# DLRM tower kernel: PSUM ring order, tile-1 transpose placement and the last step's MLP schedule rearranged

A Trainium2 kernel in raw Bass, reviewed for correctness before it was run.

## The reference

~~~python
import numpy as np
import jax
import jax.numpy as jnp
def _softmax(x, axis=-1):
    return jax.nn.softmax(x, axis=axis)
def _gelu(x):
    return jax.nn.gelu(x, approximate=True)
def _silu(x):
    return jax.nn.silu(x)
def _sigmoid(x):
    return jax.nn.sigmoid(x)
def _layernorm(x, axis=-1, eps=1e-05):
    m = jnp.mean(x, axis=axis, keepdims=True)
    v = jnp.var(x, axis=axis, keepdims=True)
    return (x - m) / jnp.sqrt(v + eps)
def _scatter_add(tgt, idx, src, axis=0):
    return tgt.at[idx].add(src)
def _segment_sum(src, seg, n):
    return jax.ops.segment_sum(src, seg, n)
kernel_name = 'mk_dlrm_tower_d1_rec_r8_1f0086'
def setup_inputs(seed: int=0):
    np.random.seed(seed)
    _w = jnp.asarray
    def _rec_inputs():
        import jax
        import jax.numpy as jnp
        _tk = jax.random.key(seed)
        ids = jnp.stack([jax.random.randint(jax.random.fold_in(_tk, 200 + f), (2048,), 0, v, jnp.int32) for f, v in enumerate([1000, 1250, 1250, 1250, 1250, 1250, 12500, 1250, 12500, 12500, 125000, 12500, 1250, 1250, 1250, 12500, 1250, 12500, 12500, 1250, 1000, 1000, 12500, 1250, 1250, 1000])], axis=1)
        tbl_0 = 0.05 * jax.random.normal(jax.random.fold_in(_tk, 500 + 0), (1000, 128), jnp.float32)
        tbl_1 = 0.05 * jax.random.normal(jax.random.fold_in(_tk, 500 + 1), (1250, 128), jnp.float32)
        tbl_2 = 0.05 * jax.random.normal(jax.random.fold_in(_tk, 500 + 2), (1250, 128), jnp.float32)
        tbl_3 = 0.05 * jax.random.normal(jax.random.fold_in(_tk, 500 + 3), (1250, 128), jnp.float32)
        tbl_4 = 0.05 * jax.random.normal(jax.random.fold_in(_tk, 500 + 4), (1250, 128), jnp.float32)
        tbl_5 = 0.05 * jax.random.normal(jax.random.fold_in(_tk, 500 + 5), (1250, 128), jnp.float32)
        tbl_6 = 0.05 * jax.random.normal(jax.random.fold_in(_tk, 500 + 6), (12500, 128), jnp.float32)
        tbl_7 = 0.05 * jax.random.normal(jax.random.fold_in(_tk, 500 + 7), (1250, 128), jnp.float32)
        tbl_8 = 0.05 * jax.random.normal(jax.random.fold_in(_tk, 500 + 8), (12500, 128), jnp.float32)
        tbl_9 = 0.05 * jax.random.normal(jax.random.fold_in(_tk, 500 + 9), (12500, 128), jnp.float32)
        tbl_10 = 0.05 * jax.random.normal(jax.random.fold_in(_tk, 500 + 10), (125000, 128), jnp.float32)
        tbl_11 = 0.05 * jax.random.normal(jax.random.fold_in(_tk, 500 + 11), (12500, 128), jnp.float32)
        tbl_12 = 0.05 * jax.random.normal(jax.random.fold_in(_tk, 500 + 12), (1250, 128), jnp.float32)
        tbl_13 = 0.05 * jax.random.normal(jax.random.fold_in(_tk, 500 + 13), (1250, 128), jnp.float32)
        tbl_14 = 0.05 * jax.random.normal(jax.random.fold_in(_tk, 500 + 14), (1250, 128), jnp.float32)
        tbl_15 = 0.05 * jax.random.normal(jax.random.fold_in(_tk, 500 + 15), (12500, 128), jnp.float32)
        tbl_16 = 0.05 * jax.random.normal(jax.random.fold_in(_tk, 500 + 16), (1250, 128), jnp.float32)
        tbl_17 = 0.05 * jax.random.normal(jax.random.fold_in(_tk, 500 + 17), (12500, 128), jnp.float32)
        tbl_18 = 0.05 * jax.random.normal(jax.random.fold_in(_tk, 500 + 18), (12500, 128), jnp.float32)
        tbl_19 = 0.05 * jax.random.normal(jax.random.fold_in(_tk, 500 + 19), (1250, 128), jnp.float32)
        tbl_20 = 0.05 * jax.random.normal(jax.random.fold_in(_tk, 500 + 20), (1000, 128), jnp.float32)
        tbl_21 = 0.05 * jax.random.normal(jax.random.fold_in(_tk, 500 + 21), (1000, 128), jnp.float32)
        tbl_22 = 0.05 * jax.random.normal(jax.random.fold_in(_tk, 500 + 22), (12500, 128), jnp.float32)
        tbl_23 = 0.05 * jax.random.normal(jax.random.fold_in(_tk, 500 + 23), (1250, 128), jnp.float32)
        tbl_24 = 0.05 * jax.random.normal(jax.random.fold_in(_tk, 500 + 24), (1250, 128), jnp.float32)
        tbl_25 = 0.05 * jax.random.normal(jax.random.fold_in(_tk, 500 + 25), (1000, 128), jnp.float32)
        _rk = jax.random.fold_in(_tk, 7)
        r_bottom_output = -0.000520686 + 1.00062 * jax.random.normal(jax.random.fold_in(_rk, 101), (2048, 128), jnp.float32)
        W_top1 = 0.0456912 * jax.random.normal(jax.random.fold_in(_tk, 801), (479, 512), jnp.float32)
        W_top2 = 0.0441942 * jax.random.normal(jax.random.fold_in(_tk, 802), (512, 256), jnp.float32)
        W_top3 = 0.0625 * jax.random.normal(jax.random.fold_in(_tk, 803), (256, 1), jnp.float32)
        b_top1 = jnp.zeros((512,), jnp.float32)
        b_top2 = jnp.zeros((256,), jnp.float32)
        return (r_bottom_output, ids, tbl_0, tbl_1, tbl_2, tbl_3, tbl_4, tbl_5, tbl_6, tbl_7, tbl_8, tbl_9, tbl_10, tbl_11, tbl_12, tbl_13, tbl_14, tbl_15, tbl_16, tbl_17, tbl_18, tbl_19, tbl_20, tbl_21, tbl_22, tbl_23, tbl_24, tbl_25, W_top1, b_top1, W_top2, b_top2, W_top3)
    r_bottom_output, ids, tbl_0, tbl_1, tbl_2, tbl_3, tbl_4, tbl_5, tbl_6, tbl_7, tbl_8, tbl_9, tbl_10, tbl_11, tbl_12, tbl_13, tbl_14, tbl_15, tbl_16, tbl_17, tbl_18, tbl_19, tbl_20, tbl_21, tbl_22, tbl_23, tbl_24, tbl_25, W_top1, b_top1, W_top2, b_top2, W_top3 = _rec_inputs()
    def _L0_rec_setup():
        import jax, jax.numpy as jnp
        import numpy as np
        NUM_FEATURES = 27
        _TRIU_I, _TRIU_J = np.triu_indices(NUM_FEATURES, k=1)
        key = jax.random.key(seed)
        k1, k2 = jax.random.split(key)
        bottom_output = jax.random.normal(k1, (2048, 128), dtype=jnp.float32)
        embeddings = jax.random.normal(k2, (2048, 26, 128), dtype=jnp.float32)
        return {'bottom_output': bottom_output, 'embeddings': embeddings}
    _L0_rec_all = _L0_rec_setup()
    _L0_rec_in = {k: v for k, v in _L0_rec_all.items() if k in ()}
    del _L0_rec_all
    return {'r_bottom_output': r_bottom_output, 'ids': ids, 'tbl_0': tbl_0, 'tbl_1': tbl_1, 'tbl_2': tbl_2, 'tbl_3': tbl_3, 'tbl_4': tbl_4, 'tbl_5': tbl_5, 'tbl_6': tbl_6, 'tbl_7': tbl_7, 'tbl_8': tbl_8, 'tbl_9': tbl_9, 'tbl_10': tbl_10, 'tbl_11': tbl_11, 'tbl_12': tbl_12, 'tbl_13': tbl_13, 'tbl_14': tbl_14, 'tbl_15': tbl_15, 'tbl_16': tbl_16, 'tbl_17': tbl_17, 'tbl_18': tbl_18, 'tbl_19': tbl_19, 'tbl_20': tbl_20, 'tbl_21': tbl_21, 'tbl_22': tbl_22, 'tbl_23': tbl_23, 'tbl_24': tbl_24, 'tbl_25': tbl_25, 'W_top1': W_top1, 'b_top1': b_top1, 'W_top2': W_top2, 'b_top2': b_top2, 'W_top3': W_top3}
def reference(r_bottom_output, ids, tbl_0, tbl_1, tbl_2, tbl_3, tbl_4, tbl_5, tbl_6, tbl_7, tbl_8, tbl_9, tbl_10, tbl_11, tbl_12, tbl_13, tbl_14, tbl_15, tbl_16, tbl_17, tbl_18, tbl_19, tbl_20, tbl_21, tbl_22, tbl_23, tbl_24, tbl_25, W_top1, b_top1, W_top2, b_top2, W_top3):
    import jax
    import jax.numpy as jnp
    def _L0_rec_ref(bottom_output, embeddings):
        import jax, jax.numpy as jnp
        import numpy as np
        NUM_FEATURES = 27
        _TRIU_I, _TRIU_J = np.triu_indices(NUM_FEATURES, k=1)
        all_emb = jnp.concatenate([bottom_output[:, None, :], embeddings], axis=1)
        gram = jnp.einsum('bfd,bgd->bfg', all_emb, all_emb)
        return gram[:, _TRIU_I, _TRIU_J]
    e = jnp.stack([tbl_0[ids[:, 0]], tbl_1[ids[:, 1]], tbl_2[ids[:, 2]], tbl_3[ids[:, 3]], tbl_4[ids[:, 4]], tbl_5[ids[:, 5]], tbl_6[ids[:, 6]], tbl_7[ids[:, 7]], tbl_8[ids[:, 8]], tbl_9[ids[:, 9]], tbl_10[ids[:, 10]], tbl_11[ids[:, 11]], tbl_12[ids[:, 12]], tbl_13[ids[:, 13]], tbl_14[ids[:, 14]], tbl_15[ids[:, 15]], tbl_16[ids[:, 16]], tbl_17[ids[:, 17]], tbl_18[ids[:, 18]], tbl_19[ids[:, 19]], tbl_20[ids[:, 20]], tbl_21[ids[:, 21]], tbl_22[ids[:, 22]], tbl_23[ids[:, 23]], tbl_24[ids[:, 24]], tbl_25[ids[:, 25]]], axis=1)
    z = _L0_rec_ref(r_bottom_output, e)
    z = z.reshape(z.shape[0], -1)
    h = jnp.concatenate([z, r_bottom_output], axis=1)
    h = jnp.maximum(h @ W_top1 + b_top1, 0.0)
    h = jnp.maximum(h @ W_top2 + b_top2, 0.0)
    y = h @ W_top3
    return y
_drawn_inputs = setup_inputs
def setup_inputs(seed=0):
    import zlib
    import numpy as np
    out = dict(_drawn_inputs(seed))
    spreads = {'b_top1': (0.0, 0.1), 'b_top2': (0.0, 0.1)}
    factors = {}
    for name, (base, spread) in spreads.items():
        noise = np.random.default_rng([zlib.crc32(name.encode()), seed]).standard_normal(out[name].shape)
        drawn = base * np.exp(spread * noise) if base else spread * noise
        out[name] = jnp.asarray(drawn.astype(out[name].dtype))
    for name, factor in factors.items():
        out[name] = (out[name] * factor).astype(out[name].dtype)
    return out
~~~

## The kernel before

This version passed the check below.

~~~python
import concourse.bass as bass
from concourse import mybir
from contextlib import ExitStack
BATCH = 2048
D = 128
N_TABLES = 26
N_FEAT = N_TABLES + 1
P = 128
TILES = BATCH // P
PAIR = 2
STEPS = TILES // PAIR
MB = PAIR * P
ROWS_PER_BLOCK = 125
ONE_HOT = {1: 1250, 2: 1250, 3: 1250, 0: 1000, 20: 1000, 21: 1000, 25: 1000}
OH = list(ONE_HOT)
OH_BLOCKS = [ONE_HOT[f] // ROWS_PER_BLOCK for f in OH]
MAX_BLOCKS = max(OH_BLOCKS)
OH_AT = [sum(OH_BLOCKS[:m]) for m in range(len(OH))]
STAGES = 4
BLOCK_KINDS = sorted(set(OH_BLOCKS))
GATHERED = [f for f in range(N_TABLES) if f not in ONE_HOT]
SLOTS = [-1] + GATHERED + OH
N_ROWS = 1 + len(GATHERED)
GROUP = 4
GROUPS = -(-N_ROWS // GROUP)
FPAD = 28
QUAD = 32
HALF = N_FEAT // 2
ROWS_PER_K = 9
KT = N_FEAT // ROWS_PER_K
KP = ROWS_PER_K * HALF
TROW = N_FEAT + HALF
H1, H2 = 512, 256
NT1, NT2 = H1 // P, H2 // P
AHEAD = [("A", m) for m in range(4)]
READ_AFTER = {1: [4], 3: [5], 4: [6]}
RING_T0 = [e for j in range(GROUPS) for e in [("T", 0, j)] + [("A", m) for m in READ_AFTER.get(j, [])]]
EARLY_T1 = GROUPS
RING = (RING_T0 + [("T", 1, j) for j in range(EARLY_T1)] + [("P", 0)]
        + [("T", 1, j) for j in range(EARLY_T1, GROUPS)] + AHEAD[:1] + [("P", 1)] + AHEAD[1:])
ENTRIES = len(RING)
BANKS = 4
BANK = [i % BANKS for i in range(ENTRIES)]
if ENTRIES % BANKS == 1:
    BANK[-1] = 1
PASSES = STEPS + 1
assert ENTRIES == PAIR * GROUPS + PAIR + len(OH)
def group_features(j):
    return range(j * GROUP, min((j + 1) * GROUP, N_ROWS))
def group_gathers(j):
    return [f for f in group_features(j) if f > 0]
def bank_of(entry):
    return BANK[RING.index(entry)]
def filled(step, entry, last=False):
    if last and entry == ("P", 1):
        return filled(step, entry) - 1
    if isinstance(step, int) and step == 0 and entry in AHEAD:
        return AHEAD.index(entry) + 1
    body = step - 1 if entry in AHEAD else step
    return len(AHEAD) + ENTRIES * body + RING.index(entry) + 1
def freed(body, entry):
    i = RING.index(entry)
    same = [k for k in range(ENTRIES) if BANK[k] == BANK[i]]
    if i > same[0]:
        before = same[same.index(i) - 1]
    elif isinstance(body, int) and body == 0:
        return max([n + 1 for n, e in enumerate(AHEAD) if bank_of(e) == BANK[i]], default=0)
    else:
        before = same[-1] - ENTRIES
    return len(AHEAD) + ENTRIES * body + before + 1
def dlrm_tower(nc, bottom, ids, oh_ids, tables, oh_tables, row_ids, w1_pairs, w1_bottom, b1, w2, b2, w3, y):
    fp32, fp32r = mybir.dt.float32, mybir.dt.float32r
    ACT = mybir.ActivationFunctionType
    ALU = mybir.AluOpType
    ctx = ExitStack()
    with ctx:
        def sb(name, shape, dt=fp32):
            return ctx.enter_context(nc.sbuf_tensor(name, shape, dt))
        def ps(name, shape):
            return ctx.enter_context(nc.psum_tensor(name, shape, fp32))
        def sem(name):
            return ctx.enter_context(nc.semaphore(name))
        NG = len(GATHERED)
        ids_sb = sb("ids_sb", [P, PAIR, NG], mybir.dt.uint32)
        emb = sb("emb", [P, PAIR, N_ROWS, D])
        embT = sb("embT", [D, PAIR, P, FPAD])
        gramT = sb("gramT", [P, PAIR, N_FEAT + 1, TROW])
        pairs = sb("pairs", [P, PAIR, KT * KP])
        pairsT = sb("pairsT", [KP, KT, PAIR, P])
        w1z_sb = sb("w1z_sb", [KP, KT, H1])
        w1b_sb = sb("w1b_sb", [D, H1])
        w2_sb = sb("w2_sb", [P, NT1, H2])
        w3_sb = sb("w3_sb", [P, NT2])
        b1_sb = sb("b1_sb", [P, NT1])
        b2_sb = sb("b2_sb", [P, NT2])
        h1_sb = sb("h1_sb", [P, NT1, MB])
        h2_sb = sb("h2_sb", [P, NT2, MB])
        y_cols = sb("y_cols", [P, TILES])
        y_rows = sb("y_rows", [TILES, P])
        ident = sb("ident", [P, P])
        oh_ids_sb = sb("oh_ids_sb", [ROWS_PER_BLOCK, len(OH), MB], mybir.dt.int32)
        row_ids_sb = sb("row_ids_sb", [ROWS_PER_BLOCK, len(BLOCK_KINDS), MAX_BLOCKS])
        staged = [sb(f"staged{i}", [ROWS_PER_BLOCK, MAX_BLOCKS, D]) for i in range(STAGES)]
        table_hi = sb("table_hi", [ROWS_PER_BLOCK, sum(OH_BLOCKS), D], fp32r)
        table_lo = sb("table_lo", [ROWS_PER_BLOCK, sum(OH_BLOCKS), D], fp32r)
        onehot = [sb(f"onehot{i}", [ROWS_PER_BLOCK, MAX_BLOCKS, MB], fp32r) for i in range(2)]
        ring = [ps(f"ring{i}", [P, GROUP, P]) for i in range(BANKS)]
        gram_ps = ps("gram_ps", [P, QUAD, QUAD])
        mlp_ps = [ps(f"mlp_ps{i}", [P, 512]) for i in range(2)]
        s_ids = [sem(f"ids_loaded_{s}") for s in range(PAIR)]
        s_bot = [sem(f"bottom_loaded_{s}") for s in range(PAIR)]
        s_const = sem("row_ids_loaded")
        s_oh_ids = [sem(f"one_hot_ids_loaded_{m}") for m in range(len(OH))]
        s_tab = [sem(f"table_staged_{i}") for i in range(STAGES)]
        s_w = sem("weights_loaded")
        s_id0 = sem("ident_zeroed")
        s_ident = sem("ident_ready")
        s_gz = sem("gram_psum_zeroed")
        s_emb = [[sem(f"gathered_{s}_{j}") for j in range(GROUPS)] for s in range(PAIR)]
        s_hi = sem("table_hi_ready")
        s_lo = sem("table_lo_ready")
        s_oh = sem("onehot_ready")
        s_fill = sem("ring_filled")
        s_free = sem("ring_copied_out")
        s_gram = sem("gram_done")
        s_gT = sem("gram_transposed")
        s_wrap = sem("gram_wrapped")
        s_pack = sem("pairs_packed")
        s_m1 = sem("h1_products")
        s_h1 = sem("h1_ready")
        s_m2 = sem("h2_products")
        s_h2 = sem("h2_ready")
        s_m3 = sem("y_product")
        s_y = sem("y_ready")
        s_yT = sem("y_transposed")
        s_rows = sem("y_rows_ready")
        s_out = sem("y_stored")
        def nth(step, m):
            return len(OH) * step + m + 1
        block = ctx.enter_context(nc.Block())
        @block.sync
        def _(sp):
            def load_tile(step, slot):
                t = step * PAIR + slot
                sp.dma_start(ids_sb[:, slot, :], ids[:, bass.ds(t, 1), :].rearrange("p t f -> p (t f)")).then_inc(s_ids[slot], 16)
                sp.dma_start(emb[:, slot, 0, :], bottom[bass.ds(t * P, P), :]).then_inc(s_bot[slot], 16)
            def load_oh_ids(step, m):
                sp.dma_start(oh_ids_sb[:, m, :], oh_ids[bass.ds(step, 1), m, :].to_broadcast([ROWS_PER_BLOCK, MB])).then_inc(s_oh_ids[m], 16)
            def reload_oh_ids(step, m):
                sp.wait_ge(s_oh, nth(step - 1, m))
                load_oh_ids(step, m)
            load_tile(0, 0)
            sp.dma_start(row_ids_sb[:, :, :], row_ids).then_inc(s_const, 16)
            for m, n in enumerate(OH_BLOCKS):
                load_oh_ids(0, m)
                if m >= STAGES:
                    sp.wait_ge(s_hi, m - STAGES + 1)
                    sp.wait_ge(s_lo, m - STAGES + 1)
                sp.dma_start(staged[m % STAGES][:, 0:n, :], oh_tables[m].rearrange("(p n) d -> p n d", n=n)).then_inc(s_tab[m % STAGES], 16)
                if m == 0:
                    load_tile(0, 1)
            sp.dma_start(w1z_sb[:, :, :], w1_pairs.rearrange("(k p) n -> p k n", p=KP)).then_inc(s_w, 16)
            sp.dma_start(w1b_sb[:, :], w1_bottom).then_inc(s_w, 16)
            sp.dma_start(w2_sb[:, :, :], w2.rearrange("(k p) n -> p k n", p=P)).then_inc(s_w, 16)
            sp.dma_start(w3_sb[:, :], w3).then_inc(s_w, 16)
            sp.dma_start(b1_sb[:, :], b1).then_inc(s_w, 16)
            sp.dma_start(b2_sb[:, :], b2).then_inc(s_w, 16)
            def loads_of(step):
                for m in range(len(AHEAD) + 1, len(OH)):
                    reload_oh_ids(step, m)
                for slot in range(PAIR):
                    sp.wait_ge(s_fill, filled(step - 1, ("T", slot, GROUPS - 1)))
                    load_tile(step, slot)
            for m in range(len(AHEAD) + 1):
                reload_oh_ids(1, m)
            with sp.Fori(1, STEPS - 1) as step:
                loads_of(step)
                for m in range(len(AHEAD) + 1):
                    reload_oh_ids(step + 1, m)
            loads_of(STEPS - 1)
            sp.wait_ge(s_rows, 1)
            sp.dma_start(y.rearrange("(t p) o -> t (p o)", p=P), y_rows[:, :]).then_inc(s_out, 16)
            sp.wait_ge(s_out, 16)
        @block.gpsimd
        def _(pool):
            pool.memset(ident[:, :], 0.0).then_inc(s_id0, 1)
            pool.wait_ge(s_id0, 1)
            pool.affine_select(out=ident[:, :], in_=ident[:, :], compare_op=ALU.not_equal, fill=1.0,
                               base=0, pattern=[[-1, P]], channel_multiplier=1).then_inc(s_ident, 1)
            def gather(step, slot, wait):
                pool.wait_ge(s_ids[slot], 16 * (step + 1))
                for j in range(GROUPS):
                    if wait:
                        pool.wait_ge(s_fill, filled(step - 1, ("T", slot, j)))
                        pool.nop(nofuse=True)
                    for f in group_gathers(j):
                        pool.indirect_dma_start(
                            out=emb[:, slot, f, :], out_offset=None, in_=tables[f - 1],
                            in_offset=bass.IndirectOffsetOnAxis(ap=ids_sb[:, slot, f - 1:f], axis=0),
                        ).then_inc(s_emb[slot][j], 16)
            for slot in range(PAIR):
                gather(0, slot, False)
            with pool.Fori(1, STEPS) as step:
                for slot in range(PAIR):
                    gather(step, slot, True)
        @block.tensor
        def _(pe):
            def wait_bank(body, entry):
                n = freed(body, entry)
                if not (isinstance(n, int) and n == 0):
                    pe.wait_ge(s_free, n)
            def read_table(step, body, m, first=False):
                entry = ("A", m)
                pe.wait_ge(s_oh, nth(step, m))
                if first:
                    pe.wait_ge(s_lo, m + 1)
                    pe.wait_ge(s_hi, m + 1)
                if body is not None:
                    wait_bank(body, entry)
                out = ring[bank_of(entry)][:, 0:PAIR, :].rearrange("p s b -> p (s b)")
                n = OH_BLOCKS[m]
                for b in range(n):
                    for part in (table_hi, table_lo):
                        last = pe.matmul(out, part[:, OH_AT[m] + b, :], onehot[m % 2][:, b, :],
                                         start=(b == 0 and part is table_hi), stop=(b == n - 1 and part is table_lo))
                last.then_inc(s_fill, 1)
            def transpose_group(step, slot, j, first):
                entry = ("T", slot, j)
                if j == 0:
                    pe.wait_ge(s_bot[slot], 16 * (step + 1))
                pe.wait_ge(s_emb[slot][j], 16 * len(group_gathers(j)) * (step + 1))
                wait_bank(step, entry)
                for i, f in enumerate(group_features(j)):
                    last = pe.transpose(ring[bank_of(entry)][:, i, :], emb[:, slot, f, :], ident[:, :])
                last.then_inc(s_fill, 1)
            def gram(step, slot, first):
                pe.wait_ge(s_free, filled(step, RING_T0[-1] if slot == 0 else ("T", 1, GROUPS - 1)))
                if first and slot == 0:
                    pe.wait_ge(s_gz, 1)
                else:
                    pe.wait_ge(s_gT, step * PAIR + slot)
                for q in range(QUAD):
                    for s in range(P // QUAD):
                        e = embT[:, slot, s * QUAD + q, 0:N_FEAT]
                        last = pe.matmul(gram_ps[s * QUAD:s * QUAD + N_FEAT, q, 0:N_FEAT], e, e,
                                         start=True, stop=True)
                last.then_inc(s_gram, 1)
            def transpose_pairs(step, slot):
                entry = ("P", slot)
                pe.wait_ge(s_pack, step * PAIR + slot + 1)
                wait_bank(step, entry)
                for k in range(KT):
                    last = pe.transpose(ring[bank_of(entry)][0:KP, k, :], pairs[:, slot, k * KP:(k + 1) * KP], ident[:, :])
                last.then_inc(s_fill, 1)
            def h1_products(p, n, tiles, pairs_in=None):
                if n >= 2:
                    pe.wait_ge(s_h1, p * NT1 + n - 1)
                out = mlp_ps[n % 2][:, 0:P * len(tiles)]
                at = slice(tiles[0], tiles[-1] + 1)
                pe.matmul(out, w1b_sb[:, n * P:(n + 1) * P], embT[:, at, :, 0], start=True, stop=False)
                if n == 0:
                    pe.wait_ge(s_free, pairs_in)
                for k in range(KT):
                    last = pe.matmul(out, w1z_sb[:, k, n * P:(n + 1) * P],
                                     pairsT[:, k, at, :].rearrange("p s b -> p (s b)"), start=False, stop=(k == KT - 1))
                last.then_inc(s_m1, 1)
            def h2_products(p, n, tiles):
                for k in range(NT1):
                    if n == 0 and k == 0:
                        pe.wait_ge(s_h1, (p + 1) * NT1 - 1)
                    if n == 0 and k == NT1 - 1:
                        pe.wait_ge(s_h1, (p + 1) * NT1)
                    last = pe.matmul(mlp_ps[n][:, 0:P * len(tiles)], w2_sb[:, k, n * P:(n + 1) * P],
                                     h1_sb[:, k, 0:P * len(tiles)], start=(k == 0), stop=(k == NT1 - 1))
                last.then_inc(s_m2, 1)
            def y_product(p, tiles):
                pe.wait_ge(s_h2, (p + 1) * NT2)
                for i in range(len(tiles)):
                    for k in range(NT2):
                        last = pe.matmul(mlp_ps[0][:, i:i + 1], h2_sb[:, k, i * P:(i + 1) * P], w3_sb[:, k:k + 1],
                                         start=(k == 0), stop=(k == NT2 - 1))
                last.then_inc(s_m3, 1)
            both = [0, 1]
            def first_tile(step, first, last):
                for entry in RING_T0:
                    if entry[0] == "T":
                        transpose_group(step, 0, entry[2], first)
                    else:
                        read_table(step, step, entry[1], first)
                if not first:
                    h2_products(step - 1, 0, both)
                gram(step, 0, first)
            def step_of(step, first):
                first_tile(step, first, False)
                for j in range(EARLY_T1):
                    transpose_group(step, 1, j, first)
                if not first:
                    h2_products(step - 1, 1, both)
                transpose_pairs(step, 0)
                for j in range(EARLY_T1, GROUPS):
                    transpose_group(step, 1, j, first)
                gram(step, 1, first)
                read_table(step + 1, step, 0)
                transpose_pairs(step, 1)
                if not first:
                    y_product(step - 1, both)
                read_table(step + 1, step, 1)
                if first:
                    pe.wait_ge(s_w, 16 * 6)
                else:
                    pe.wait_ge(s_y, step)
                h1_products(step, 0, both, filled(step, ("P", 1)))
                h1_products(step, 1, both)
                read_table(step + 1, step, 2)
                h1_products(step, 2, both)
                h1_products(step, 3, both)
                read_table(step + 1, step, 3)
            def last_step(step):
                first_tile(step, False, True)
                for j in range(EARLY_T1):
                    transpose_group(step, 1, j, False)
                h2_products(step - 1, 1, both)
                transpose_pairs(step, 0)
                y_product(step - 1, both)
                pe.wait_ge(s_y, step)
                for n in range(NT1):
                    h1_products(step, n, [0], filled(step, ("P", 0)))
                for j in range(EARLY_T1, GROUPS):
                    transpose_group(step, 1, j, False)
                h2_products(step, 0, [0])
                gram(step, 1, False)
                h2_products(step, 1, [0])
                y_product(step, [0])
                transpose_pairs(step, 1)
                pe.wait_ge(s_y, step + 1)
                for n in range(NT1):
                    h1_products(step + 1, n, [1], filled(step, ("P", 1), True))
                for n in range(NT2):
                    h2_products(step + 1, n, [1])
                y_product(step + 1, [1])
            pe.wait_ge(s_ident, 1)
            for m in range(len(AHEAD)):
                read_table(0, None, m, True)
            step_of(0, True)
            with pe.Fori(1, STEPS - 1) as step:
                step_of(step, False)
            last_step(STEPS - 1)
            pe.wait_ge(s_y, PASSES)
            pe.transpose(mlp_ps[1][0:TILES, 0:P], y_cols[:, :], ident[:, :]).then_inc(s_yT, 1)
        @block.scalar
        def _(act):
            def copy_out(step, entry, last=False):
                act.wait_ge(s_fill, filled(step, entry, last))
                bank = ring[bank_of(entry)]
                if entry[0] == "A":
                    out, src = embT[:, :, :, N_ROWS + entry[1]], bank[:, 0:PAIR, :]
                elif entry[0] == "T":
                    n = len(group_features(entry[2]))
                    at = entry[2] * GROUP
                    out, src = embT[:, entry[1], :, at:at + n], bank[:, 0:n, :].rearrange("p f b -> p b f")
                else:
                    out, src = pairsT[:, :, entry[1], :], bank[0:KP, 0:KT, :]
                nc.scalar.copy(out, src).then_inc(s_free, 1)
            def pack_pairs(step, slot):
                t = step * PAIR + slot
                act.wait_ge(s_gT, t + 1)
                nc.scalar.copy(gramT[:, slot, HALF + 1:N_FEAT, N_FEAT:TROW],
                               gramT[:, slot, HALF + 1:N_FEAT, 0:HALF]).then_inc(s_wrap, 1)
                act.wait_ge(s_wrap, t + 1)
                skew = gramT[:, slot, :, :].rearrange("p g f -> p (g f)")[:, 1:1 + N_FEAT * (TROW + 1)]
                nc.scalar.copy(pairs[:, slot, :].rearrange("p (g c) -> p g c", c=HALF),
                               skew.rearrange("p (g c) -> p g c", c=TROW + 1)[:, :, 0:HALF]).then_inc(s_pack, 1)
            def h1_relu(p, n, tiles):
                act.wait_ge(s_m1, p * NT1 + n + 1)
                nc.scalar.activation(h1_sb[:, n, 0:P * len(tiles)], mlp_ps[n % 2][:, 0:P * len(tiles)], ACT.Relu,
                                     bias=b1_sb[:, n:n + 1]).then_inc(s_h1, 1)
            def h2_relu(p, n, tiles):
                act.wait_ge(s_m2, p * NT2 + n + 1)
                nc.scalar.activation(h2_sb[:, n, 0:P * len(tiles)], mlp_ps[n][:, 0:P * len(tiles)], ACT.Relu,
                                     bias=b2_sb[:, n:n + 1]).then_inc(s_h2, 1)
            def y_out(p, out):
                act.wait_ge(s_m3, p + 1)
                nc.scalar.copy(out, mlp_ps[0][:, 0:out.shape[1]]).then_inc(s_y, 1)
            both = [0, 1]
            def y_out_step(step):
                y_out(step, y_cols[:, bass.ds(step * PAIR, PAIR)])
            def first_tile(step, first):
                for entry in RING_T0:
                    copy_out(step, entry)
                if not first:
                    h2_relu(step - 1, 0, both)
                for j in range(EARLY_T1):
                    copy_out(step, ("T", 1, j))
                    if j == 1:
                        pack_pairs(step, 0)
            def step_of(step, first):
                first_tile(step, first)
                if not first:
                    h2_relu(step - 1, 1, both)
                copy_out(step, ("P", 0))
                for j in range(EARLY_T1, GROUPS):
                    copy_out(step, ("T", 1, j))
                pack_pairs(step, 1)
                copy_out(step + 1, ("A", 0))
                copy_out(step, ("P", 1))
                if not first:
                    y_out_step(step - 1)
                copy_out(step + 1, ("A", 1))
                h1_relu(step, 0, both)
                h1_relu(step, 1, both)
                copy_out(step + 1, ("A", 2))
                h1_relu(step, 2, both)
                h1_relu(step, 3, both)
                copy_out(step + 1, ("A", 3))
            def y_out_tile(p, step, tile):
                y_out(p, y_cols[:, step * PAIR + tile:step * PAIR + tile + 1])
            def last_step(step):
                first_tile(step, False)
                h2_relu(step - 1, 1, both)
                copy_out(step, ("P", 0))
                y_out_step(step - 1)
                for n in range(NT1):
                    h1_relu(step, n, [0])
                for j in range(EARLY_T1, GROUPS):
                    copy_out(step, ("T", 1, j))
                h2_relu(step, 0, [0])
                h2_relu(step, 1, [0])
                pack_pairs(step, 1)
                y_out_tile(step, step, 0)
                copy_out(step, ("P", 1), True)
                for n in range(NT1):
                    h1_relu(step + 1, n, [1])
                for n in range(NT2):
                    h2_relu(step + 1, n, [1])
                y_out_tile(step + 1, step, 1)
            for m, n in enumerate(OH_BLOCKS):
                act.wait_ge(s_tab[m % STAGES], 16 * (m // STAGES + 1))
                nc.scalar.copy(table_hi[:, OH_AT[m]:OH_AT[m] + n, :], staged[m % STAGES][:, 0:n, :]).then_inc(s_hi, 1)
                if 1 <= m <= len(AHEAD):
                    copy_out(0, ("A", m - 1))
            act.wait_ge(s_w, 16 * 6)
            step_of(0, True)
            with act.Fori(1, STEPS - 1) as step:
                step_of(step, False)
            last_step(STEPS - 1)
            act.wait_ge(s_yT, 1)
            nc.scalar.copy(y_rows[:, :], mlp_ps[1][0:TILES, 0:P]).then_inc(s_rows, 1)
        @block.vector
        def _(dve):
            def make_onehot(step, m, first=False):
                n = OH_BLOCKS[m]
                dve.wait_ge(s_oh_ids[m], 16 * (step + 1))
                if not (first and m < 2):
                    before = (step, m - 2) if m >= 2 else (step - 1, max(k for k in range(len(OH)) if k % 2 == m % 2))
                    dve.wait_ge(s_fill, filled(before[0], ("A", before[1])))
                rows = row_ids_sb[:, BLOCK_KINDS.index(n), 0:n]
                nc.vector.tensor_tensor(
                    out=onehot[m % 2][:, 0:n, :],
                    in0=oh_ids_sb[:, m, :].unsqueeze(1).to_broadcast([ROWS_PER_BLOCK, n, MB]),
                    in1=rows.unsqueeze(2).to_broadcast([ROWS_PER_BLOCK, n, MB]),
                    op=ALU.is_equal).then_inc(s_oh, 1)
            def transpose_gram(step, slot):
                t = step * PAIR + slot
                dve.wait_ge(s_gram, t + 1)
                nc.vector.transpose(gramT[:, slot, 0:N_FEAT, 0:QUAD],
                                    gram_ps[:, :, 0:N_FEAT].rearrange("p q g -> p g q")).then_inc(s_gT, 1)
            def step_of(step, first):
                if not first:
                    for m in range(len(AHEAD) + 1, len(OH)):
                        make_onehot(step, m)
                make_onehot(step + 1, 0)
                transpose_gram(step, 0)
                make_onehot(step + 1, 1)
                transpose_gram(step, 1)
                for m in range(2, len(AHEAD) + 1):
                    make_onehot(step + 1, m)
            def last_step(step):
                for m in range(len(AHEAD) + 1, len(OH)):
                    make_onehot(step, m)
                transpose_gram(step, 0)
                transpose_gram(step, 1)
            def split_lo(m):
                n = OH_BLOCKS[m]
                dve.wait_ge(s_tab[m % STAGES], 16 * (m // STAGES + 1))
                dve.wait_ge(s_hi, m + 1)
                nc.vector.tensor_tensor(out=table_lo[:, OH_AT[m]:OH_AT[m] + n, :], in0=staged[m % STAGES][:, 0:n, :],
                                        in1=table_hi[:, OH_AT[m]:OH_AT[m] + n, :].bitcast(fp32), op=ALU.subtract).then_inc(s_lo, 1)
            nc.vector.memset(gram_ps[:, :, :], 0.0).then_inc(s_gz, 1)
            dve.wait_ge(s_const, 16)
            for m in range(len(OH)):
                make_onehot(0, m, True)
                split_lo(m)
            step_of(0, True)
            with dve.Fori(1, STEPS - 1) as step:
                step_of(step, False)
            last_step(STEPS - 1)
def kernel(**inputs):
    import numpy as np
    import concourse.bacc as bacc
    from concourse import mybir as mb
    from concourse.bass_utils import run_bass_kernel_spmd as run
    nc = bacc.Bacc("TRN2", target_bir_lowering=False, num_devices=1)
    arrays = {}
    def dram_in(name, a):
        a = np.ascontiguousarray(a)
        arrays[name] = a
        return nc.dram_tensor(name, a.shape, mb.dt.from_np(a.dtype), kind="ExternalInput").ap()
    n_pairs = N_FEAT * HALF
    pair_row = {pair: i for i, pair in enumerate(zip(*(v.tolist() for v in np.triu_indices(N_FEAT, k=1))))}
    feature = [f + 1 for f in SLOTS]
    order = np.array([pair_row[tuple(sorted((feature[g], feature[(g + 1 + c) % N_FEAT])))]
                      for g in range(N_FEAT) for c in range(HALF)])
    row_ids = np.zeros((ROWS_PER_BLOCK, len(BLOCK_KINDS), MAX_BLOCKS), np.float32)
    for i, n in enumerate(BLOCK_KINDS):
        row_ids[:, i, :n] = np.arange(ROWS_PER_BLOCK * n).reshape(ROWS_PER_BLOCK, n)
    w1 = np.asarray(inputs["W_top1"])
    ids = np.asarray(inputs["ids"])
    args = [
        dram_in("bottom", inputs["r_bottom_output"]),
        dram_in("ids", ids[:, GATHERED].view(np.uint32).reshape(TILES, P, len(GATHERED)).transpose(1, 0, 2)),
        dram_in("oh_ids", ids[:, OH].reshape(STEPS, MB, len(OH)).transpose(0, 2, 1)),
        [dram_in(f"tbl_{f}", inputs[f"tbl_{f}"]) for f in GATHERED],
        [dram_in(f"tbl_{f}", inputs[f"tbl_{f}"]) for f in OH],
        dram_in("row_ids", row_ids),
        dram_in("w1_pairs", w1[order]),
        dram_in("w1_bottom", w1[n_pairs:]),
        dram_in("b1", np.asarray(inputs["b_top1"]).reshape(NT1, P).T),
        dram_in("w2", inputs["W_top2"]),
        dram_in("b2", np.asarray(inputs["b_top2"]).reshape(NT2, P).T),
        dram_in("w3", np.asarray(inputs["W_top3"]).reshape(NT2, P).T),
    ]
    y = nc.dram_tensor("y", (BATCH, 1), mb.dt.float32, kind="ExternalOutput").ap()
    dlrm_tower(nc, *args, y)
    r = run(nc, [arrays], core_ids=[0])
    return r.results[0]["y"]
~~~

## The change

The change keeps PE and ACT busier around the second tile's Gram product. One transpose group of tile 1 and two look-ahead table reads now fill the time while pairs are packed and transposed. In the last step the two 128-row halves of the MLP are interleaved. The second half gets its own PSUM, the two banks of `gram_ps`, which are free after the last Gram transpose, and its own columns of `h1_sb` and `h2_sb`.

~~~diff
--- before.py
+++ after.py
@@ -34,11 +34,11 @@
 NT1, NT2 = H1 // P, H2 // P
 AHEAD = [("A", m) for m in range(4)]
 READ_AFTER = {1: [4], 3: [5], 4: [6]}
 RING_T0 = [e for j in range(GROUPS) for e in [("T", 0, j)] + [("A", m) for m in READ_AFTER.get(j, [])]]
-EARLY_T1 = GROUPS
+EARLY_T1 = GROUPS - 1
 RING = (RING_T0 + [("T", 1, j) for j in range(EARLY_T1)] + [("P", 0)]
-        + [("T", 1, j) for j in range(EARLY_T1, GROUPS)] + AHEAD[:1] + [("P", 1)] + AHEAD[1:])
+        + [("T", 1, j) for j in range(EARLY_T1, GROUPS)] + AHEAD[:2] + [("P", 1)] + AHEAD[2:])
 ENTRIES = len(RING)
 BANKS = 4
 BANK = [i % BANKS for i in range(ENTRIES)]
 if ENTRIES % BANKS == 1:
@@ -52,9 +52,9 @@
 def bank_of(entry):
     return BANK[RING.index(entry)]
 def filled(step, entry, last=False):
     if last and entry == ("P", 1):
-        return filled(step, entry) - 1
+        return filled(step, entry) - 2
     if isinstance(step, int) and step == 0 and entry in AHEAD:
         return AHEAD.index(entry) + 1
     body = step - 1 if entry in AHEAD else step
     return len(AHEAD) + ENTRIES * body + RING.index(entry) + 1
@@ -134,8 +134,14 @@
         s_y = sem("y_ready")
         s_yT = sem("y_transposed")
         s_rows = sem("y_rows_ready")
         s_out = sem("y_stored")
+        def mlp_out(n, tiles):
+            if tiles == [1]:
+                return gram_ps[:, n * QUAD // 2:(n + 1) * QUAD // 2, :].rearrange("p q g -> p (q g)")[:, 0:P]
+            return mlp_ps[n][:, 0:P * len(tiles)]
+        def columns(tiles):
+            return slice(tiles[0] * P, (tiles[-1] + 1) * P)
         def nth(step, m):
             return len(OH) * step + m + 1
         block = ctx.enter_context(nc.Block())
         @block.sync
@@ -254,9 +260,9 @@
                 last.then_inc(s_fill, 1)
             def h1_products(p, n, tiles, pairs_in=None):
                 if n >= 2:
                     pe.wait_ge(s_h1, p * NT1 + n - 1)
-                out = mlp_ps[n % 2][:, 0:P * len(tiles)]
+                out = mlp_out(n % 2, tiles)
                 at = slice(tiles[0], tiles[-1] + 1)
                 pe.matmul(out, w1b_sb[:, n * P:(n + 1) * P], embT[:, at, :, 0], start=True, stop=False)
                 if n == 0:
                     pe.wait_ge(s_free, pairs_in)
@@ -269,16 +275,15 @@
                     if n == 0 and k == 0:
                         pe.wait_ge(s_h1, (p + 1) * NT1 - 1)
                     if n == 0 and k == NT1 - 1:
                         pe.wait_ge(s_h1, (p + 1) * NT1)
-                    last = pe.matmul(mlp_ps[n][:, 0:P * len(tiles)], w2_sb[:, k, n * P:(n + 1) * P],
-                                     h1_sb[:, k, 0:P * len(tiles)], start=(k == 0), stop=(k == NT1 - 1))
+                    last = pe.matmul(mlp_out(n, tiles), w2_sb[:, k, n * P:(n + 1) * P], h1_sb[:, k, columns(tiles)], start=(k == 0), stop=(k == NT1 - 1))
                 last.then_inc(s_m2, 1)
             def y_product(p, tiles):
                 pe.wait_ge(s_h2, (p + 1) * NT2)
                 for i in range(len(tiles)):
                     for k in range(NT2):
-                        last = pe.matmul(mlp_ps[0][:, i:i + 1], h2_sb[:, k, i * P:(i + 1) * P], w3_sb[:, k:k + 1],
+                        last = pe.matmul(mlp_out(0, tiles)[:, i:i + 1], h2_sb[:, k, columns([tiles[i]])], w3_sb[:, k:k + 1],
                                          start=(k == 0), stop=(k == NT2 - 1))
                 last.then_inc(s_m3, 1)
             both = [0, 1]
             def first_tile(step, first, last):
@@ -298,14 +303,14 @@
                     h2_products(step - 1, 1, both)
                 transpose_pairs(step, 0)
                 for j in range(EARLY_T1, GROUPS):
                     transpose_group(step, 1, j, first)
+                read_table(step + 1, step, 0)
                 gram(step, 1, first)
-                read_table(step + 1, step, 0)
-                transpose_pairs(step, 1)
                 if not first:
                     y_product(step - 1, both)
                 read_table(step + 1, step, 1)
+                transpose_pairs(step, 1)
                 if first:
                     pe.wait_ge(s_w, 16 * 6)
                 else:
                     pe.wait_ge(s_y, step)
@@ -320,22 +325,24 @@
                 for j in range(EARLY_T1):
                     transpose_group(step, 1, j, False)
                 h2_products(step - 1, 1, both)
                 transpose_pairs(step, 0)
-                y_product(step - 1, both)
-                pe.wait_ge(s_y, step)
-                for n in range(NT1):
-                    h1_products(step, n, [0], filled(step, ("P", 0)))
                 for j in range(EARLY_T1, GROUPS):
                     transpose_group(step, 1, j, False)
+                y_product(step - 1, both)
+                gram(step, 1, False)
+                pe.wait_ge(s_y, step)
+                for n in range(NT1 - 1):
+                    h1_products(step, n, [0], filled(step, ("P", 0)))
+                transpose_pairs(step, 1)
+                h1_products(step, NT1 - 1, [0])
+                h1_products(step + 1, 0, [1], filled(step, ("P", 1), True))
                 h2_products(step, 0, [0])
-                gram(step, 1, False)
+                h1_products(step + 1, 1, [1])
                 h2_products(step, 1, [0])
+                for n in range(2, NT1):
+                    h1_products(step + 1, n, [1])
                 y_product(step, [0])
-                transpose_pairs(step, 1)
-                pe.wait_ge(s_y, step + 1)
-                for n in range(NT1):
-                    h1_products(step + 1, n, [1], filled(step, ("P", 1), True))
                 for n in range(NT2):
                     h2_products(step + 1, n, [1])
                 y_product(step + 1, [1])
             pe.wait_ge(s_ident, 1)
@@ -371,20 +378,20 @@
                 nc.scalar.copy(pairs[:, slot, :].rearrange("p (g c) -> p g c", c=HALF),
                                skew.rearrange("p (g c) -> p g c", c=TROW + 1)[:, :, 0:HALF]).then_inc(s_pack, 1)
             def h1_relu(p, n, tiles):
                 act.wait_ge(s_m1, p * NT1 + n + 1)
-                nc.scalar.activation(h1_sb[:, n, 0:P * len(tiles)], mlp_ps[n % 2][:, 0:P * len(tiles)], ACT.Relu,
+                nc.scalar.activation(h1_sb[:, n, columns(tiles)], mlp_out(n % 2, tiles), ACT.Relu,
                                      bias=b1_sb[:, n:n + 1]).then_inc(s_h1, 1)
             def h2_relu(p, n, tiles):
                 act.wait_ge(s_m2, p * NT2 + n + 1)
-                nc.scalar.activation(h2_sb[:, n, 0:P * len(tiles)], mlp_ps[n][:, 0:P * len(tiles)], ACT.Relu,
+                nc.scalar.activation(h2_sb[:, n, columns(tiles)], mlp_out(n, tiles), ACT.Relu,
                                      bias=b2_sb[:, n:n + 1]).then_inc(s_h2, 1)
-            def y_out(p, out):
+            def y_out(p, out, tiles):
                 act.wait_ge(s_m3, p + 1)
-                nc.scalar.copy(out, mlp_ps[0][:, 0:out.shape[1]]).then_inc(s_y, 1)
+                nc.scalar.copy(out, mlp_out(0, tiles)[:, 0:len(tiles)]).then_inc(s_y, 1)
             both = [0, 1]
             def y_out_step(step):
-                y_out(step, y_cols[:, bass.ds(step * PAIR, PAIR)])
+                y_out(step, y_cols[:, bass.ds(step * PAIR, PAIR)], both)
             def first_tile(step, first):
                 for entry in RING_T0:
                     copy_out(step, entry)
                 if not first:
@@ -401,36 +408,40 @@
                 for j in range(EARLY_T1, GROUPS):
                     copy_out(step, ("T", 1, j))
                 pack_pairs(step, 1)
                 copy_out(step + 1, ("A", 0))
-                copy_out(step, ("P", 1))
                 if not first:
                     y_out_step(step - 1)
                 copy_out(step + 1, ("A", 1))
+                copy_out(step, ("P", 1))
                 h1_relu(step, 0, both)
                 h1_relu(step, 1, both)
                 copy_out(step + 1, ("A", 2))
                 h1_relu(step, 2, both)
                 h1_relu(step, 3, both)
                 copy_out(step + 1, ("A", 3))
             def y_out_tile(p, step, tile):
-                y_out(p, y_cols[:, step * PAIR + tile:step * PAIR + tile + 1])
+                y_out(p, y_cols[:, step * PAIR + tile:step * PAIR + tile + 1], [tile])
             def last_step(step):
                 first_tile(step, False)
                 h2_relu(step - 1, 1, both)
                 copy_out(step, ("P", 0))
-                y_out_step(step - 1)
-                for n in range(NT1):
-                    h1_relu(step, n, [0])
                 for j in range(EARLY_T1, GROUPS):
                     copy_out(step, ("T", 1, j))
+                y_out_step(step - 1)
+                h1_relu(step, 0, [0])
+                pack_pairs(step, 1)
+                for n in range(1, NT1 - 1):
+                    h1_relu(step, n, [0])
+                copy_out(step, ("P", 1), True)
+                h1_relu(step, NT1 - 1, [0])
+                h1_relu(step + 1, 0, [1])
                 h2_relu(step, 0, [0])
+                h1_relu(step + 1, 1, [1])
                 h2_relu(step, 1, [0])
-                pack_pairs(step, 1)
+                for n in range(2, NT1):
+                    h1_relu(step + 1, n, [1])
                 y_out_tile(step, step, 0)
-                copy_out(step, ("P", 1), True)
-                for n in range(NT1):
-                    h1_relu(step + 1, n, [1])
                 for n in range(NT2):
                     h2_relu(step + 1, n, [1])
                 y_out_tile(step + 1, step, 1)
             for m, n in enumerate(OH_BLOCKS):
~~~

## The check

The check is the build for the chip, then a run in the instruction-level simulator with its race detector on. The run must end, and the outputs must be finite and agree with the reference within bounds. The ways it can end:

A. it passes
B. a data race: two accesses to the same memory (SBUF, PSUM or DRAM) that nothing orders, a PSUM bank conflict among them
C. a semaphore race: a wait that different increments can meet, or an increment or clear that is not ordered with a wait and can change what the wait sees
D. deadlock or hang: instructions wait on each other for ever, whether the build finds the cycle, the simulator stops, or the run times out
E. NaN or inf turns up in an output or on the way
F. wrong values: finite, but they differ from the reference by more than the check allows
G. a read of memory that was never written or still holds another tile's data, or an access out of bounds
H. the build refuses the kernel: no space, an operand or instruction that the hardware rules do not allow, or a check of the builder such as low-precision accumulation
I. the chip stops the program with an error

## The review, before the run

**Ring order and counts.** `EARLY_T1` is 4, so RING is T00 T01 A4 T02 T03 A5 T04 A6 (0–7), T10–T13 (8–11), P0 (12), T14 (13), A0 A1 (14, 15), P1 (16), A2 A3 (17, 18). ENTRIES is 19 and BANK is `i % 4`.
- PE in `step_of` fills in this order: P0, T14, `read_table(step + 1, step, 0)`, gram, y, A1, P1, A2, A3.
- ACT copies in the same order, so `s_fill` and `s_free` stay in step.
- The last step skips A0 and A1 before P1. T14 is 4+133+14 = 151 and P1 is 152. `filled(step, entry) - 2` gives 154−2 = 152, which is right for both the copy and the `h1_products` wait.

**Bank reuse.** Predecessors are T14←T11, A0←T12, A1←T13, P1←P0, A2←T14, A3←A0. Across bodies they are T00←P1, T01←A2, A4←A3, T02←A1.
- For body 0, `freed` gives none, 3, 4 and 2 for T00, T01, A4 and T02.
- The initial A0 and A3 share bank 2 without a ring wait, as they did before. `s_hi >= 4` comes from an ACT copy issued after A0's copy-out.

**`embT` columns: the most doubtful steady-state place.** The A0 read now precedes `gram(step, 1)`, so A0's `s_fill` no longer proves that gram has finished reading column 20. ACT runs `pack_pairs(step, 1)` before `copy_out(step + 1, ("A", 0))`, and that starts with `act.wait_ge(s_gT, t + 1)`. The DVE transpose behind it waits on `s_gram`. The chain PE→DVE→ACT closes the hazard for A0 and A1. `h1_products` reads only column 0, which the A copies do not touch.

**`gram_ps` as MLP output: the place that deserves least trust.** `mlp_out(n, [1])` takes q 16n..16n+15, one 2 KiB bank each, first 128 columns.
- The last reader is `transpose_gram(7, 1)`. PE's `transpose_pairs(7, 1)` waits `s_pack >= 16`, set by ACT after `s_gT >= 16`. It precedes `h1_products(8, 0)`, including that call's first matmul, which is issued before its `s_free` wait.
- Bank 0 is rewritten by h1(8,2) after `s_h1 >= 33` and by h2(8,0) after 35. Bank 1 is rewritten by h1(8,3) after 34 and by h2(8,1) after 36. `y_product(8)` waits `s_h2 >= 18`.
- The Trainium skill's page "PSUM — Partial Sum Buffer" says a starting matmul clears the written bits of the whole bank. No two open groups share a bank here: h1(8,·) is in `gram_ps`, while h2(7,·) is in `mlp_ps`.

**`mlp_ps` in the last step.** h1(7,0) follows `s_y >= 7`. h1(7,2) and h1(7,3) wait 29 and 30. h2(7,0) waits 31, then 32, which also frees bank 1 for h2(7,1). The dropped `s_y` wait is not needed, because pass 8 no longer uses `mlp_ps[0]`. The final transpose waits `s_y >= 9`, and y_out runs 7+1+1 times.

**Last-step deadlock.**
- PE order: h1(7,0..2), P1, h1(7,3), h1(8,0), h2(7,0), h1(8,1), h2(7,1), h1(8,2..3), y(7), h2(8), y(8).
- ACT order: relu(7,0), pack, relu(7,1..2), copy P1, relu(7,3), relu(8,0), h2relu(7,0), relu(8,1), h2relu(7,1), relu(8,2..3), y, h2relu(8), y.
- Every wait names something earlier on the other engine. The `s_m1`, `s_h1`, `s_m2` and `s_h2` counts run to 36, 36, 18 and 18 in the same order on both sides.

**Steady-state deadlock.** A0 needs `make_onehot(step+1, 0)`, which DVE issues before `transpose_gram(step, 0)`. A1's one-hot comes before `transpose_gram(step, 1)`. A2 and A3 come after it, and so do their reads. The `s_fill` waits of SP and Pool are only on T entries of the previous body.

**SBUF halves.** `columns([0])` is 0:128 and `columns([1])` is 128:256, written and read consistently. The P1 copy writes `pairsT[:, :, 1, :]` while h1(7,3) reads slot 0, so they are disjoint.

**Shapes, space, numerics.** The `rearrange` on `gram_ps` is contiguous. No new allocation is made. The arithmetic is unchanged.

Chances: A 91%, B 4%, C 1%, D 1%, E 0.5%, F 1%, G 0.5%, H 0.8%, I 0.2%.
Forecast: A.

## The result

The version passed the check.

## An earlier try

An earlier version of this change failed with a data race:

~~~text
RaceCondition: Single-core race (core 0)
WRITE(embT) without proper synchronization with prior op READ(embT) which is PE instruction #316, but this WRITE is only synchronized with PE instructions through #315.
Prior Instruction I-880 :  PE Matmult wait:S[gram_transposed]>=1 out=[dt.float32@gram_ps_set:[[1024, 27], [1, 27]]] in=[dt.float32@embT_set+3584:[[7168, 128], [1, 27]], dt.float32@embT_set+3584:[[7168, 128], [1, 27]]] start_tensor_calc=True stop_tensor_calc=True tile_size=(128, 32) tile_position=(0, 0) 
Current Instruction I-2215 : ACT TensorCopy wait:S[ring_filled]>=19 out=[dt.float32@embT_set+20:[[7168, 128], [28, 256]]] in=[dt.float32@ring2_set:[[512, 128], [1, 256]]]  update:S[ring_copied_out]++1
~~~

From that version to this one:

~~~diff
--- before.py
+++ after.py
@@ -407,8 +407,8 @@
                 copy_out(step, ("P", 0))
                 for j in range(EARLY_T1, GROUPS):
                     copy_out(step, ("T", 1, j))
+                pack_pairs(step, 1)
                 copy_out(step + 1, ("A", 0))
-                pack_pairs(step, 1)
                 if not first:
                     y_out_step(step - 1)
                 copy_out(step + 1, ("A", 1))
~~~

## Which parts matter

Each of these was run through the same check:

- the change without its part at lines 308 to 375 (from `if first:`) of the kernel before: deadlocked ("DeadlockException: Deadlock detected! / simulate(): machine quiescent with 41 timeline(s) still parked — deadlock: /   core 0 I-1033: parked on DeviceAcquire { device: Engine { engine: PE, component: WAIT_STAGE }, role: OTHER, parts: DeviceParts { mask: 65535, mode: 0 } }")

## Why

**A0's copy against tile 1's Gram product.** This is the place an earlier try decides. Column 20 of `embT` (`N_ROWS + entry[1]`, with `N_ROWS` = 20) is written by ACT's `copy_out(step + 1, ("A", 0))` and read by PE's `gram(step, 1)`.

In the kernel before, PE issued that gram ahead of the A0 read, so A0's `s_fill` already covered the gram. Now `read_table(step + 1, step, 0)` stands ahead of `gram(step, 1, first)`, and A0's count says nothing about the gram.

The order now comes only from ACT. `pack_pairs(step, 1)` precedes the A0 copy and begins with `act.wait_ge(s_gT, t + 1)`. DVE raises `s_gT` after `dve.wait_ge(s_gram, t + 1)`, and the gram's last matmul raises `s_gram`.

The earlier try had the two ACT lines the other way round, and the detector named this pair.
- The write waits `S[ring_filled]>=19`. That is `filled(1, ("A", 0))`: 4 + 0 + 14 + 1, so the body with step 0.
- The write lands at `embT_set+20`.
- The read waits `S[gram_transposed]>=1` and starts at 3584 = 128·28, which is slot 1 of step 0.

Moving `pack_pairs(step, 1)` up one line is the whole difference between that version and this one. A1 has a second protection: PE reads it after the gram.

**PE and ACT must change together.** The run without the part at lines 308 to 375 deadlocked. The inserted `transpose_pairs(step, 1)` sits right at the edge of that range. The line `if first:` is itself unchanged, so a part that starts there most likely begins with the inserted line. The parked PE instruction, I-1033, is only 153 past the step-0 matmul I-880 of the earlier try, which also points to a stop in step 0, so to the first reading. Either reading ends in a cycle.
- If it was dropped, `step_of` never fills P1. In step 0, PE's fills stop at 20 (A1). ACT's `copy_out(step, ("P", 1))` waits for 21. PE stands at `h1_products(step, 0, ...)`, whose `s_free` wait is also 21 and which only that copy can meet.
- If it was kept, the old PE `last_step` has `pe.wait_ge(s_y, step)` before the transpose of T14, while the new ACT `last_step` copies T14 out before `y_out_step(step - 1)`. PE waits for ACT's `s_y`, and ACT waits for PE's `s_fill`.

**P1 in the last step.** A0 and A1 come before P1 in `RING` and are skipped there, so `return filled(step, entry) - 2` gives 154 − 2 = 152, one past T14's 151. With the old −1, ACT would wait for 153, which PE never reaches; not run.

**`gram_ps` as MLP output.** `transpose_pairs(step, 1)` precedes `h1_products(step + 1, 0, [1], ...)` on PE and waits `s_pack >= 16`. ACT raises that only after `s_gT >= 16`, when DVE has read the last Gram. Putting that product's first matmul, which is issued ahead of its `s_free` wait, before the transpose would let PE write while DVE still reads; not run.

**Activation halves.** `columns(tiles)` sends pass 8 to columns 128:256. Without it, `h1_relu(step + 1, 0, [1])` could overwrite columns that `h2_products(step, ...)` still has to read; not run.

**What is not settled.** The pass covers these last three only as a whole, since no run removes one of them alone. The printed deadlock message does not say which semaphore the parked PE instruction wanted.

## On a chip

The pass does not show the kernel on silicon, and no chip run is shown. The Trainium skill's page "PSUM — Partial Sum Buffer" says that two engines touching one bank and quadrant at once raise an error and can return wrong data. By the code, PE and ACT use different banks of `gram_ps` and `mlp_ps` or are ordered by `s_h1`, `s_m1`, `s_m2`, `s_h2`, `s_m3`, `s_y` and `s_yT`, but this has not been observed on a chip.

## The review in hindsight

The forecast of A was right. The deciding step was the paragraph on `embT` columns: "A0's `s_fill` no longer proves that gram has finished reading column 20". It saw that the reorder on PE had removed one of two protections. It then closed the gap with ACT's order, `pack_pairs(step, 1)` before the A0 copy, through `act.wait_ge(s_gT, t + 1)`. That is exactly the pair the earlier try raced on and exactly the line that repaired it.

The run with a part left out bears on the review's check that PE's fills and ACT's copies in `step_of` have the same order, or on its last-step trace if the inserted transpose was kept in that run.

The review gave least trust to `gram_ps` rather than to the A0 copy. Its chain there holds by the code, but no run shown tests that place alone. The only race shown lay at the place it called the most doubtful in the steady state. This did not affect the forecast.

## What to carry to other kernels

When work is moved earlier on one engine, list what its semaphore used to prove about the instructions it has overtaken. Then find another wait, already there or added, for each of those, on the engine that overwrites the data. Here a swap of two adjacent lines on ACT separated a race from a pass. When two engines share one running count, change the order of increments and the order of waits together, and recount any stretch that skips entries.
